# Decoder block: cross-attention, expert mixture, tree-routed feed-forward, self-attention

A Trainium2 kernel in raw Bass, and a series of changes to it. Each change is traced through the code, then its result is given.

The kernel takes eight samples of 128 tokens through a cross-attention, a 16-expert mixture, a second attention, a tree-routed feed-forward net and a self-attention. In the first attention the tensor engine turns normalized x and raised keys into PSUM bank `TA`. The scalar and vector engines store them as `xst` and `kst`, and 32 units (four per sample) produce scores, exponentials and value products. The value rows are kept as three BF16 parts in `vparts`, built in turn by `value_part` on the scalar engine and `value_rest` on the vector engine, which count their steps on `s_vp`. Each engine runs its own unrolled instruction stream, and explicit semaphores order the sharing of SBUF buffers and PSUM banks between engines and, in many places, within one engine.

## The inputs

The reference program's inputs, by name, type and shape:

~~~text
x: float32 [8, 128, 128]
ctx_1024: float32 [8, 120, 128]
mask_BxS2_bk0: bool [8, 120]
L0_xattn_Wv: float32 [8, 8]
L0_xattn_Wk: float32 [8, 8]
L0_xattn_Wq: float32 [8, 8]
L0_xattn_Wo: float32 [128, 128]
L0_xattn_bo: float32 [128]
L0_ffn_shared_up: float32 [2, 64, 128]
L0_ffn_shared_down: float32 [2, 128, 64]
L0_ffn_routed_up: float32 [16, 64, 128]
L0_ffn_routed_down: float32 [16, 128, 64]
L0_ffn_router_w: float32 [16, 128]
L1_xattn_Wq: float32 [128, 128]
L1_xattn_bq: float32 [128]
L1_xattn_Wk: float32 [128, 128]
L1_xattn_bk: float32 [128]
L1_xattn_Wv: float32 [128, 128]
L1_xattn_bv: float32 [128]
L1_xattn_Wo: float32 [128, 128]
L1_xattn_bo: float32 [128]
L1_ffn_q_node_w: float32 [15, 128]
L1_ffn_q_node_b: float32 [15]
L1_ffn_q_w1: float32 [16, 128, 64]
L1_ffn_q_b1: float32 [16, 64]
L1_ffn_q_w2: float32 [16, 64, 128]
L1_ffn_q_b2: float32 [16, 128]
L1_ffn_k_node_w: float32 [15, 128]
L1_ffn_k_node_b: float32 [15]
L1_ffn_k_w1: float32 [16, 128, 64]
L1_ffn_k_b1: float32 [16, 64]
L1_ffn_k_w2: float32 [16, 64, 128]
L1_ffn_k_b2: float32 [16, 128]
L1_ffn_v_node_w: float32 [15, 128]
L1_ffn_v_node_b: float32 [15]
L1_ffn_v_w1: float32 [16, 128, 64]
L1_ffn_v_b1: float32 [16, 64]
L1_ffn_v_w2: float32 [16, 64, 128]
L1_ffn_v_b2: float32 [16, 128]
~~~

## The kernel

This version passes the check below. Parts that the changes do not touch are left out, as marked.

~~~python
from contextlib import ExitStack
import concourse.bass as bass
from concourse import mybir
F32 = mybir.dt.float32
F32R = mybir.dt.float32r
F16 = mybir.dt.float16
BF16 = mybir.dt.bfloat16
U8 = mybir.dt.uint8
ALU = mybir.AluOpType
ACT = mybir.ActivationFunctionType
AX = mybir.AxisListType
B, T, D = 8, 128, 128
S2 = 120
HEADS, HD = 16, 8
BLOCKS, TILES = 4, 4
HALF = B // 2
NT = HALF * T
NK = HALF * S2
UNITS = B * TILES
VCOLS = 3 * HD + 1
EXPERTS, TOPK, PAIRS = 16, 4, 9
NETS, LEAVES, NODES, CHUNKS = 3, 16, 15, 8
UPB = NETS * CHUNKS
SEL = 64
EPS = 1e-5
SCALE = float(D) ** -0.5
NEG = -1e9
RING = 4
LAG0, LAG = 3, 2
CUTS, CUT = 6, 512
CUTS0, CUT0 = 3, 384
BIG = 2.0 ** 100
NORMS = ((0, 0), (0, 1), (1, 0), (1, 1), (2, 0), (3, 0), (2, 1), (3, 1))
C_ID, C_SX, C_BX, C_SK, C_BK, C_PART, C_LEAF, C_END = 0, 128, 129, 130, 131, 132, 135, 151
V_BK, V_BV, V_BQ, V_END = 0, 1, 2, 3
R_BO0, R_BO1, R_NB, R_END = 0, 128, 256, 256 + NETS * NODES
def build(nc: bass.Bass, x, ctx, ctxT, mask, consts, gsel, blockw, woT, up0, down0, router,
          attnw, cols, rows, w1, w2, nodew, leafb, out):
    stack = ExitStack()
    with stack:
        def sb(name, shape, dt=F32):
            return stack.enter_context(nc.sbuf_tensor(name, shape, dt))
        def sem(name):
            return stack.enter_context(nc.semaphore(name))
        bank = [stack.enter_context(nc.psum_tensor(f"bank{i}", [128, 512], F32)) for i in range(8)]
        TA, OUT = bank[0], bank[1]
        SC, SCT = (bank[2], bank[4]), (bank[3], bank[5])
        SIDE0, OTURN = bank[6], bank[7]
        UP, GATE, ACC = (bank[4], bank[5]), (bank[6], bank[3]), bank[7]
        FUP, FACC = bank[4:7], (bank[7], bank[3])
        TURN, SIDE, MIX = bank[0], bank[1], bank[2]
# ... lines 52 to 78 left out
        vareps = sb("vareps", [T, len(NORMS), HALF])
        rstd = sb("rstd", [T, len(NORMS), HALF])
        minushalf = sb("minushalf", [T, HALF])
        xn = sb("xn", [T, HALF, D])
        xnT = sb("xnT", [D, NT])
        xh, xl = sb("xh", [D, 2, NT], F32R), sb("xl", [D, 2, NT], F32R)
        brep = sb("brep", [128, BLOCKS, 128])
        cvo = sb("cvo", [128, 128])
        xrep = sb("xrep", [T, BLOCKS * TILES, 4, HD])
        ring = sb("ring", [128, 2 * RING, NT], F32R)
        acth, actl = ring[:, 0:RING, :], ring[:, RING:2 * RING, :]
        usplit = ring[:, 0:2, :]
        kst = ring[:, 2:4, 0:BLOCKS * S2].rearrange("p i (j k) -> p i j k", j=BLOCKS)
        xst = ring[:, 4:6, :].rearrange("p i (j t) -> p i j t", j=BLOCKS)
        vparts = sb("vparts", [S2, B, HEADS, VCOLS], BF16)
        negmax = sb("negmax", [T, 4, BLOCKS], BF16)
        probs_buf = sb("probs_buf", [128, 3, BLOCKS * T])
        probT = probs_buf[0:S2, :, :]
        probh, probl = sb("probh", [S2, 3, BLOCKS * T], F16), sb("probl", [S2, 3, BLOCKS * T], F16)
        rden = sb("rden", [T, HEADS])
        osum = sb("osum", [T, D])
        onorm = sb("onorm", [T, D])
        onT = sb("onT", [D, T])
# ... lines 102 to 111 left out
        gparts = sb("gparts", [T, HALF, 3, EXPERTS], BF16)
        gT = sb("gT", [48, 2, NT], BF16)
        shared = sb("shared", [128, 8 * NT])
        gated = shared[:, 0:RING * NT].rearrange("p (i t) -> p i t", i=RING)
        gelu = shared[:, 6 * NT:8 * NT].rearrange("p (i t) -> p i t", i=2)
        gsel_f32 = shared[0:48, 0:2 * NT].rearrange("p (c m) -> p c m", c=PAIRS - 1)
        maskf, kT1, vT1, cB = (shared[:, i * B * S2:(i + 1) * B * S2] for i in range(4))
        qkvT = shared[:, 0:NETS * NT].rearrange("p (n t) -> p n t", n=NETS)
        vnat = shared[:, NETS * NT:(NETS + 1) * NT].rearrange("p (b d) -> p b d", b=HALF)
        yT = sb("yT", [D, NT])
        mscale = sb("mscale", [128, B * S2])
        mneg = maskf
        aK = sb("aK", [128, B * S2])
        cmask = sb("cmask", [128, B * S2])
        vo = ctx_sb
        aexp = probs_buf[:, 0, :].rearrange("t (b k) -> t b k", b=HALF)
        apT = probs_buf[:, 1, :].rearrange("t (b k) -> t b k", b=HALF)
        sc1 = probs_buf[:, 2, 0:NK]
        sc2 = sb("sc2", [T, NK])
# ... lines 131 to 169 left out
            sem("attn1_scores"), sem("attn1_step"), sem("attn1_exp"), sem("attn1_pT_psum"), sem("attn1_pT"),
            sem("attn1_out"), sem("x3"))
        s_lb, s_ns, s_tree, s_selrow, s_selp, s_selT = (
            sem("leaf_bias_step"), sem("node_scores"), sem("tree_step"), sem("selrow"), sem("selT_psum"), sem("selT"))
        s_fu, s_fh, s_fl, s_fd, s_net, s_qkv = (
            sem("ffn_up"), sem("ffn_hi"), sem("ffn_lo"), sem("ffn_down"), sem("net_out"), sem("net_taken"))
        s_vb, s_vn, s_ds, s_dm, s_de, s_dpT, s_dT, s_do, s_dr, s_out = (
            sem("v_back"), sem("v_rows"), sem("self_scores"), sem("self_step"), sem("self_exp"), sem("self_pT_psum"),
            sem("self_pT"), sem("self_out"), sem("self_rec"), sem("out_ready"))
        def out_bank(b):
            return TA if b == B - 1 else OTURN
        block = stack.enter_context(nc.Block())
        @block.sync
        def _(sp):
            sp.dma_start(blockw_sb[:, :, :], blockw).then_inc(s_early, 16)
            sp.dma_start(c_sb[:, :], consts).then_inc(s_early, 16)
            sp.dma_start(ctxT_sb[:, :], ctxT).then_inc(s_early, 16)
            sp.dma_start(woT_sb[:, :], woT).then_inc(s_early, 16)
            sp.dma_start(ctx_sb[:, :, :], ctx.rearrange("b s d -> s b d")).then_inc(s_ctx, 16)
            sp.dma_start(staged[:, UP0], up0).then_inc(s_w0, 16)
            sp.dma_start(staged[:, DOWN0], down0).then_inc(s_w0, 16)
            sp.wait_ge(s_lo0, 2 * CUTS0)
            sp.dma_start(staged[:, :], w1).then_inc(s_w1, 16)
            sp.wait_ge(s_lo1, CUTS)
            sp.dma_start(staged[:, :], w2).then_inc(s_w2, 16)
            for b in range(B):
                sp.wait_ge(s_out, b + 1)
                sp.dma_start(out[b, :, :], xres[:, b, :]).then_inc(s_stored, 16)
            sp.wait_ge(s_stored, 16 * B)
        @block.gpsimd
        def _(pool):
            def reciprocal_deviation(k):
                pool.wait_ge(s_mv, k + 1)
                pool.tensor_scalar(vareps[:, k, :], meanvar[:, k, :, 1], EPS, None, ALU.add).then_inc(s_ve, 1)
                pool.wait_ge(s_ve, k + 1)
                pool.tensor_tensor(rstd[:, k, :], vareps[:, k, :], minushalf[:, :], ALU.pow).then_inc(s_rstd, 1)
            def prob_lo(n):
                pool.wait_ge(s_ph, n + 1)
                if n >= 3:
                    pool.wait_ge(s_pv, n - 2)
                pool.tensor_tensor(probl[:, n % 3, :], probT[:, n % 3, :], probh[:, n % 3, :], ALU.subtract).then_inc(s_pl, 1)
            def xlo(k):
                pool.wait_ge(s_xh, k + 1)
                pool.tensor_tensor(xl[:, k % 2, :], xnT[:, :], xh[:, k % 2, :].bitcast(F32), ALU.subtract).then_inc(s_xl, 1)
            def moe_lo(m):
                pool.wait_ge(s_ah, m + 1)
                if m >= RING:
                    pool.wait_ge(s_dn, m - RING + 1)
                src = gated[:, m % RING, :] if m % PAIRS else gelu[:, m % 2, :]
                pool.tensor_tensor(actl[:, m % RING, :], src, acth[:, m % RING, :].bitcast(F32), ALU.subtract
                                   ).then_inc(s_al, 1)
            def w2_lo(k):
                pool.wait_ge(s_hi2, k + 1)
                c = slice(k * CUT, (k + 1) * CUT)
                pool.tensor_tensor(w2l[:, c], staged[:, c], w2h[:, c].bitcast(F32), ALU.subtract).then_inc(s_lo2, 1)
            pool.memset(minushalf[:, :], -0.5).then_inc(s_memset, 1)
            pool.memset(vparts[:, :, :, 3 * HD:VCOLS], 1.0).then_inc(s_memset, 1)
            pool.memset(selrow[:, :, 3, :, :], 0.0).then_inc(s_selzero, 1)
            pool.wait_ge(s_memset, 1)
            reciprocal_deviation(0)
            pool.wait_ge(s_early, 16 * 4)
# ... lines 231 to 273 left out
        def _(act):
# ... lines 275 to 283 left out
            def sign_x(b):
                act.wait_ge(s_xraw, b + 1)
                if b:
                    act.wait_ge(s_xst, b)
                act.activation(usplit[:, 0, :], TA[:, :], ACT.Identity, scale=c_sb[:, C_SX:C_SX + 1]).then_inc(s_xsign, 1)
            def sign_k(b):
                act.wait_ge(s_kraw, b + 1)
                if b:
                    act.wait_ge(s_kst, b)
                act.activation(usplit[:, 1, 0:BLOCKS * S2], TA[:, 0:BLOCKS * S2], ACT.Identity, scale=c_sb[:, C_SK:C_SK + 1]
                               ).then_inc(s_ksign, 1)
            def value_part(k):
                act.wait_ge(s_ctx, 16)
                if k:
                    act.wait_ge(s_vp, 2)
                src = ctx_sb if k == 0 else shared[0:S2, 4 * NT:6 * NT].rearrange("s (b d) -> s b d", b=B)
                act.activation(vparts[:, :, :, k * HD:(k + 1) * HD].rearrange("s b h e -> s (b h) e"),
                               src[:, :, :].rearrange("s b (h e) -> s (b h) e", e=HD), ACT.Copy).then_inc(s_vp, 1)
            def exp_unit(n):
                act.wait_ge(s_sT, n + 1)
                if n >= 3:
                    act.wait_ge(s_pl, n - 2)
                act.activation(probT[:, n % 3, :], SCT[n % 2][0:S2, :], ACT.Exp, scale=SCALE).then_inc(s_p, 1)
            def prob_hi(n):
                act.wait_ge(s_p, n + 1)
                if n >= 3:
                    act.wait_ge(s_pv, n - 2)
                act.activation(probh[:, n % 3, :], probT[:, n % 3, :], ACT.Copy).then_inc(s_ph, 1)
            def turn_out(b):
                act.wait_ge(s_onp, b + 1)
                if b:
                    act.wait_ge(s_y0, b)
                act.activation(onT[:, :], out_bank(b)[:, 0:T], ACT.Copy).then_inc(s_onT, 1)
            def context_product(i):
                act.wait_ge(s_ck, i + 1)
                if i == 0:
                    act.wait_ge(s_gsel, 1)
                    act.wait_ge(s_vp, 4)
                dst, bias = [(kT1, V_BK), (vT1, V_BV), (aK, None), (cB, None)][i // 2]
                h = i % 2
                kw = {} if bias is None else {"bias": cols_sb[:, bias:bias + 1]}
                act.activation(dst[:, h * NK:(h + 1) * NK], SIDE0[:, 0:NK], ACT.Identity, **kw).then_inc(s_ckr, 1)
            def split_x(k):
                q = (0, 1, 3, 5)[k]
                act.wait_ge(s_xnT, q + 1)
                if k >= 2:
                    act.wait_ge(s_up, PAIRS * (k - 1))
                act.activation(xh[:, k % 2, :], xnT[:, :], ACT.Copy).then_inc(s_xh, 1)
            def exp_logits(h):
                act.wait_ge(s_lsh, h + 1)
                act.activation(lexp[:, :, :], lshift[:, :, :], ACT.Exp).then_inc(s_lex, 1)
            def w0_hi(k):
                if k == 0:
                    act.wait_ge(s_w0, 32)
                hi, c = (up0h, down0h)[k // CUTS0], slice(k % CUTS0 * CUT0, (k % CUTS0 + 1) * CUT0)
                act.activation(hi[:, c], staged[:, k * CUT0:(k + 1) * CUT0], ACT.Copy).then_inc(s_hi0, 1)
            def w1_hi(k):
                if k == 0:
                    act.wait_ge(s_w1, 16)
                c = slice(k * CUT, (k + 1) * CUT)
                act.activation(w1h[:, c], staged[:, c], ACT.Copy).then_inc(s_hi1, 1)
            def w2_hi(k):
                if k == 0:
                    act.wait_ge(s_w2, 16)
                c = slice(k * CUT, (k + 1) * CUT)
                act.activation(w2h[:, c], staged[:, c], ACT.Copy).then_inc(s_hi2, 1)
            sign_x(0)
            sign_k(0)
            value_part(0)
            value_part(1)
            for n in range(UNITS):
                b, p = divmod(n, TILES)
                if p == 0 and b >= 2:
                    turn_out(b - 2)
                if p == 0 and b + 1 < B:
                    sign_x(b + 1)
                exp_unit(n)
                prob_hi(n)
                if p == 1 and b + 1 < B:
                    sign_k(b + 1)
                if 2 <= n < 2 + 2 * CUTS0:
                    w0_hi(n - 2)
                if 14 <= n < 14 + CUTS:
                    w1_hi(n - 14)
                if 26 <= n < 26 + CUTS:
                    w2_hi(n - 26)
                if 4 <= n < 12:
                    context_product(n - 4)
                if n == 26:
# ... lines 373 to 376 left out
            def moe_hi(m):
                if m % PAIRS:
                    act.wait_ge(s_ga, m - m // PAIRS)
                else:
                    act.wait_ge(s_ge, m + 1)
                if m >= RING:
                    act.wait_ge(s_dn, m - RING + 1)
                src = gated[:, m % RING, :] if m % PAIRS else gelu[:, m % 2, :]
                act.activation(acth[:, m % RING, :], src, ACT.Copy).then_inc(s_ah, 1)
            def moe_gelu(m):
                act.wait_ge(s_up, m + 1)
# ... lines 388 to 394 left out
            def take_y(h):
                act.wait_ge(s_dn, PAIRS * (h + 1))
                if h:
                    act.wait_ge(s_yb, h)
                act.activation(yT[:, :], ACC[:, :], ACT.Copy).then_inc(s_yT, 1)
            def attn1_exp(h):
                act.wait_ge(s_am, 4 * h + 3)
                if h:
                    act.wait_ge(s_apT, h)
                for i in range(HALF):
                    act.activation(aexp[:, i, 0:S2], sc2[:, i * S2:(i + 1) * S2], ACT.Exp, bias=amax[:, i:i + 1],
                                   accum_out=asum[:, i:i + 1]).then_inc(s_ae, 1)
            def attn1_pT(h):
                act.wait_ge(s_apT, h + 1)
                if h:
                    act.wait_ge(s_av, h)
                act.activation(apT[0:S2, :, :].rearrange("p b t -> p (b t)"), TURN[0:S2, :], ACT.Copy).then_inc(s_aT, 1)
            def ffn_hi(m):
                act.wait_ge(s_fu, m + 1)
                if m >= RING:
                    act.wait_ge(s_fd, m - RING + 1)
                act.activation(acth[:, m % RING, :], FUP[m % 3][:, :], ACT.Relu).then_inc(s_fh, 1)
            def take_net(j):
                act.wait_ge(s_net, j + 1)
                if j == 3:
                    act.wait_ge(s_ds, 1)
                if j == 5:
                    act.wait_ge(s_vb, 1)
                act.activation(qkvT[:, j % 3, :], FACC[j % 2][:, :], ACT.Copy).then_inc(s_qkv, 1)
            def self_exp(h):
                act.wait_ge(s_dm, 2 * h + 2)
                for i in range(HALF):
                    act.activation(aexp[:, i, :], SIDE[:, i * T:(i + 1) * T], ACT.Exp, scale=SCALE, bias=amax[:, i:i + 1],
                                   accum_out=asum[:, i:i + 1]).then_inc(s_de, 1)
            def self_pT(h):
                act.wait_ge(s_dpT, h + 1)
                if h:
                    act.wait_ge(s_do, h)
                act.activation(apT[:, :, :].rearrange("p b t -> p (b t)"), TURN[:, :], ACT.Copy).then_inc(s_dT, 1)
# ... lines 434 to 470 left out
                if k == 22:
                    self_exp(1)
            self_pT(1)
            take_net(5)
        @block.vector
        def _(dve):
            def ln_stats(k):
                l, h = NORMS[k]
                dve.wait_ge(*[(s_x, 16), (s_x1, HALF * (h + 1)), (s_x2, h + 1), (s_x3, HALF * (h + 1))][l])
                for i in range(HALF):
                    dve.bn_stats(stats[:, i, :], xs[l][:, HALF * h + i, :]).then_inc(s_stats, 1)
                dve.wait_ge(s_stats, HALF * (k + 1))
                for i in range(HALF):
                    last = dve.bn_aggr(meanvar[:, k, i, :], stats[:, i, :])
                last.then_inc(s_mv, 1)
            def normalize(k):
                l, h = NORMS[k]
                dve.wait_ge(s_rstd, k + 1)
                if k > 2:
                    dve.wait_ge(s_tp, k - 2)
                for i in range(HALF):
                    dve.tensor_scalar(xn[:, i, :], xs[l][:, HALF * h + i, :], meanvar[:, k, i, 0:1], rstd[:, k, i:i + 1],
                                      ALU.subtract, ALU.mult).then_inc(s_xn, 1)
            def take_xnT(q):
                dve.wait_ge(s_tp, q + 1)
                if q:
                    dve.wait_ge(*[(s_lg, 1), (s_lg, 2), (s_as, 1), (s_ns, 1), (s_as, 2)][q - 1])
                if q in (1, 2, 4):
                    dve.wait_ge(s_xl, {1: 1, 2: 2, 4: 3}[q])
                dve.tensor_copy(xnT[:, :], (SIDE0 if q == 0 else TURN)[:, :]).then_inc(s_xnT, 1)
            def repeat_x(b):
                k, i = divmod(b, HALF)
                dve.wait_ge(s_rstd, k + 1)
                if b:
                    dve.wait_ge(s_xraw, b)
                dve.tensor_scalar(xrep[:, :, :, :],
                                  x0[:, b, :].rearrange("t (g e) -> t g e", e=HD)[:, :, None, :].broadcast_to([T, 16, 4, HD]),
                                  meanvar[:, k, i, 0:1], rstd[:, k, i:i + 1], ALU.subtract, ALU.mult).then_inc(s_xrep, 1)
            def stack_x(b):
                dve.wait_ge(s_xsign, b + 1)
                if b >= 2:
                    dve.wait_ge(s_sT, 4 * b - 4)
                dve.scalar_tensor_tensor(xst[:, b % 2, :, :].rearrange("p j t -> p (j t)"), TA[:, :],
                                         c_sb[:, C_BX:C_BX + 1], usplit[:, 0, :].bitcast(F32), ALU.mult, ALU.add
                                         ).then_inc(s_xst, 1)
            def stack_k(b):
                dve.wait_ge(s_ksign, b + 1)
                if b >= 2:
                    dve.wait_ge(s_sT, 4 * b - 4)
                dve.scalar_tensor_tensor(kst[:, b % 2, :, :].rearrange("p j t -> p (j t)"), TA[:, 0:BLOCKS * S2],
                                         c_sb[:, C_BK:C_BK + 1], usplit[:, 1, 0:BLOCKS * S2].bitcast(F32), ALU.mult, ALU.add
                                         ).then_inc(s_kst, 1)
            def value_rest(k):
                dve.wait_ge(s_vp, 2 * k + 1)
                if k == 0:
                    dve.wait_ge(s_ctx, 16)
                res = shared[0:S2, 4 * NT:6 * NT].rearrange("s (g e) -> s g e", e=HD)
                src = ctx_sb[:, :, :].rearrange("s b (h e) -> s (b h) e", e=HD) if k == 0 else res
                parts = vparts[:, :, :, :].rearrange("s b h v -> s (b h) v")
                dst = res if k == 0 else parts[:, :, 2 * HD:3 * HD]
                dve.tensor_tensor(dst, src, parts[:, :, k * HD:(k + 1) * HD], ALU.subtract).then_inc(s_vp, 1)
            def max_unit(n):
                dve.wait_ge(s_sc, n + 1)
                if n >= 4:
                    dve.wait_ge(s_sT, n - 3)
                dve.tensor_reduce(negmax[:, n % 4, :], SC[n % 2][:, 0:BLOCKS * S2].rearrange("t (j k) -> t j k", k=S2),
                                  AX.X, ALU.max, negate=True).then_inc(s_nm, 1)
            def normalize_out(b):
                O = OUT[:, 0:HEADS * VCOLS].rearrange("t (h v) -> t h v", v=VCOLS)
                dve.wait_ge(s_pv, TILES * (b + 1))
                dve.reciprocal(rden[:, :], O[:, :, 3 * HD]).then_inc(s_rd, 1)
                dve.tensor_reduce(osum[:, :].rearrange("t (h e) -> t h e", e=HD),
                                  O[:, :, 0:3 * HD].rearrange("t h (s e) -> t h e s", s=3), AX.X, ALU.add).then_inc(s_rd, 1)
                dve.wait_ge(s_rd, 2 * b + 2)
                if b:
                    dve.wait_ge(s_onp, b)
                dve.tensor_tensor(onorm[:, :].rearrange("t (h e) -> t h e", e=HD), osum[:, :].rearrange("t (h e) -> t h e", e=HD),
                                  rden[:, :, None].broadcast_to([T, HEADS, HD]), ALU.mult).then_inc(s_on, 1)
            def add_x1(b):
                dve.wait_ge(s_y0, b + 1)
                dve.wait_ge(s_xbo, 1)
                dve.tensor_tensor(xres[:, b, :], out_bank(b)[:, D:2 * D], xres[:, b, :], ALU.add).then_inc(s_x1, 1)
            def mask_scale():
                dve.wait_ge(s_mid, 16 * 6)
                dve.wait_ge(s_gsel, 1)
                dve.tensor_scalar(mscale[:, :], mask_u8[:, :], SCALE, None, ALU.mult).then_inc(s_mk, 1)
            def mask_negative():
                dve.tensor_scalar(mneg, mask_u8[:, :], -NEG, NEG, ALU.mult, ALU.add).then_inc(s_mk, 1)
            def mask_bias_scale():
                dve.wait_ge(s_ckr, 8)
                dve.wait_ge(s_mk, 2)
                dve.tensor_tensor(cmask[:, :], cB, mscale[:, :], ALU.mult).then_inc(s_mk, 1)
            def mask_bias_add():
                dve.wait_ge(s_mk, 3)
                dve.tensor_tensor(cmask[:, :], cmask[:, :], mneg, ALU.add).then_inc(s_mk, 1)
            def take_vo(h):
                dve.wait_ge(s_ck, 9 + h)
                dve.tensor_tensor(vo[:, HALF * h:HALF * (h + 1), :], SIDE0[0:S2, :].rearrange("s (b d) -> s b d", d=D),
                                  rows_sb[0:S2, None, R_BO1:R_BO1 + D].broadcast_to([S2, HALF, D]), ALU.add).then_inc(s_vo, 1)
            def gate_start(h):
                L = (SIDE0 if h == 0 else MIX)[:, 0:HALF * EXPERTS].rearrange("t (b e) -> t b e", e=EXPERTS)
# ... lines 572 to 596 left out
            def four_largest(g0):
                dve.wait_ge(s_gstep, g0 + 4)
                for i in range(HALF):
                    dve.max(top8[:, i, :], probs[:, i, :]).then_inc(s_gstep, 1)
                dve.wait_ge(s_gstep, g0 + 8)
                dve.memset(top8[:, :, TOPK:8], -1.0).then_inc(s_gstep, 1)
            def gate_off_top(g0):
                dve.wait_ge(s_gstep, g0 + 9)
                for i in range(HALF):
                    dve.match_replace(rest[:, i, :], top8[:, i, :], probs[:, i, :], 0.0).then_inc(s_gstep, 1)
                dve.wait_ge(s_gstep, g0 + 13)
                dve.tensor_tensor(gate[:, :, :], probs[:, :, :], rest[:, :, :], ALU.subtract).then_inc(s_gstep, 1)
# ... lines 609 to 619 left out
            def take_gateT(h):
                dve.wait_ge(s_gTp, h + 1)
                dve.tensor_copy(gT[:, h, :], (SIDE0 if h == 0 else MIX)[0:48, :].bitcast(BF16)[:, 0:NT]).then_inc(s_gT, 1)
            def moe_gated(m):
                r = m - m // PAIRS - 1
                dve.wait_ge(s_ge, m + 1)
                dve.wait_ge(s_gb, r + 1)
                if m >= RING:
                    dve.wait_ge(s_al, m - RING + 1)
                dve.tensor_tensor(gated[:, m % RING, :], gelu[:, m % 2, :], GATE[r % 2][:, :], ALU.mult).then_inc(s_ga, 1)
            def add_x2(h):
                dve.wait_ge(s_yb, h + 1)
                half = xres[:, HALF * h:HALF * (h + 1), :].rearrange("t b d -> t (b d)")
                dve.tensor_tensor(half, TURN[:, :], half, ALU.add).then_inc(s_x2, 1)
# ... lines 634 to 671 left out
            def leaf_down():
                dve.wait_ge(s_lb, 7)
                dve.tensor_copy(ldown[:, :, :], scomb[:, :, 64:192]).then_inc(s_lb, 1)
            def leaf_up(a):
                dve.tensor_tensor(lup[:, a, :, :], scomb[:, a, None, 0:64].broadcast_to([128, LEAVES, 64]),
                                  c_sb[:, C_LEAF:C_LEAF + LEAVES, None].broadcast_to([128, LEAVES, 64]), ALU.mult
                                  ).then_inc(s_lb, 1)
            def route(h):
# ... lines 680 to 688 left out
                dve.tensor_copy(lev[1][:, :, 1], right[:, :, 0]).then_inc(s_tree, 1)
                dve.tensor_scalar(lev[1][:, :, 0], right[:, :, 0], -1.0, 1.0, ALU.mult, ALU.add).then_inc(s_tree, 1)
                for d in range(1, 4):
                    n = 2 ** d
                    dve.wait_ge(s_tree, t0 + 2 + 2 * d)
                    kids = lev[d + 1][:, :, :].rearrange("t g (n two) -> t g n two", two=2)
                    dve.tensor_tensor(kids[:, :, :, 1], lev[d][:, :, :], right[:, :, n - 1:2 * n - 1], ALU.mult).then_inc(s_tree, 1)
                    dve.wait_ge(s_tree, t0 + 3 + 2 * d)
                    dve.tensor_tensor(kids[:, :, :, 0], lev[d][:, :, :], kids[:, :, :, 1], ALU.subtract).then_inc(s_tree, 1)
                dve.wait_ge(s_tree, t0 + 10)
                leaf = lev[4][:, :, :].rearrange("t (b n) l -> t b n l", b=HALF)
                if h:
                    dve.wait_ge(s_selp, h)
                dve.tensor_scalar(selrow[:, :, 0:3, 0, :], leaf, -1.0, 1.0, ALU.mult, ALU.add).then_inc(s_tree, 1)
                for s in (1, 2, 3):
                    last = dve.tensor_copy(selrow[:, :, 0:3, s, :], leaf)
                last.then_inc(s_selrow, 1)
            def take_selT(h):
                dve.wait_ge(s_selp, h + 1)
                dve.tensor_copy(selT[:, h, :, :], SIDE[:, :].bitcast(BF16).rearrange("p (a t) -> p a t", a=2)).then_inc(s_selT, 1)
            def ffn_lo(m):
                dve.wait_ge(s_fh, m + 1)
                if m >= RING:
                    dve.wait_ge(s_fd, m - RING + 1)
                dve.scalar_tensor_tensor(actl[:, m % RING, :], FUP[m % 3][:, :], 0.0, acth[:, m % RING, :].bitcast(F32),
                                         ALU.max, ALU.subtract).then_inc(s_fl, 1)
            def self_v(h):
                dve.wait_ge(s_vb, h + 1)
                if h:
                    dve.wait_ge(s_do, h)
                dve.tensor_copy(vnat[:, :, :].rearrange("t b d -> t (b d)"), TURN[:, :]).then_inc(s_vn, 1)
            def self_max(h):
                dve.wait_ge(s_ds, h + 1)
                dve.tensor_reduce(dmax[:, :], SIDE[:, :].rearrange("t (b k) -> t b k", k=T), AX.X, ALU.max).then_inc(s_dm, 1)
                dve.wait_ge(s_dm, 2 * h + 1)
                dve.tensor_scalar(amax[:, :], dmax[:, :], -SCALE, None, ALU.mult).then_inc(s_dm, 1)
            def self_rec(h):
                dve.wait_ge(s_de, HALF * (h + 1))
                dve.reciprocal(arec[:, :], asum[:, :]).then_inc(s_dr, 1)
            def self_out(h):
                dve.wait_ge(s_dr, h + 1)
                dve.wait_ge(s_do, h + 1)
                for i in range(HALF):
                    b = HALF * h + i
                    dve.scalar_tensor_tensor(xres[:, b, :], MIX[:, i * T:(i + 1) * T], arec[:, i:i + 1], xres[:, b, :],
                                             ALU.mult, ALU.add).then_inc(s_out, 1)
            ln_stats(0)
            dve.wait_ge(s_fold, 2)
            dve.tensor_copy(brep[:, :, :].rearrange("p j (t c e) -> p (j t) c e", t=TILES, c=4),
                            OUT[:, 0:D].rearrange("p (g e) -> p g e", e=HD)[:, :, None, :].broadcast_to([128, 16, 4, HD])
                            ).then_inc(s_brep, 1)
            dve.tensor_copy(cvo[:, :], OUT[:, D:2 * D]).then_inc(s_cvo, 1)
            repeat_x(0)
            stack_x(0)
            stack_k(0)
            ln_stats(1)
            value_rest(0)
            value_rest(1)
            repeat_x(1)
            for n in range(UNITS):
                b, p = divmod(n, TILES)
                max_unit(n)
                if p == 0 and b + 1 < B:
                    stack_x(b + 1)
                if p == 1 and b >= 2:
                    add_x1(b - 2)
                if p == 2 and b + 1 < B:
                    stack_k(b + 1)
                if p == 2 and b:
                    normalize_out(b - 1)
                if p == 3 and b + 2 < B:
                    repeat_x(b + 2)
# ... lines 761 to 865 left out
        def _(pe):
            def split_product(dst, w, x_, w_cols, first, last):
                (wh, wl), (x_hi, x_lo) = w, x_
                pe.matmul(dst, wl[:, w_cols], x_hi, start=first, stop=False)
                pe.matmul(dst, wh[:, w_cols], x_lo, start=False, stop=False)
                return pe.matmul(dst, wh[:, w_cols], x_hi, start=False, stop=last)
            def turn_x(b):
                pe.wait_ge(s_xrep, b + 1)
                if b:
                    pe.wait_ge(s_kst, b)
                rep = xrep[:, :, :, :].rearrange("t g c e -> t (g c e)")
                for j in range(BLOCKS):
                    last = pe.transpose(TA[:, j * T:(j + 1) * T], rep[:, j * 128:(j + 1) * 128], ident)
                last.then_inc(s_xraw, 1)
            def raise_k(b):
                pe.wait_ge(s_brep, 1)
                pe.wait_ge(s_xst, b + 1)
                for j in range(BLOCKS):
                    last = pe.matmul(TA[:, j * S2:(j + 1) * S2], brep[:, j, :], ctxT_sb[:, b * S2:(b + 1) * S2],
                                     start=True, stop=True)
                last.then_inc(s_kraw, 1)
            def keys(p, j, b):
                return kst[32 * p:32 * p + 32, b % 2, j, :]
            def queries(p, j, b):
                return xst[32 * p:32 * p + 32, b % 2, j, :]
            def scores(n):
                b, p = divmod(n, TILES)
                pe.wait_ge(s_xst, b + 1)
                pe.wait_ge(s_kst, b + 1)
                if n >= 2:
                    pe.wait_ge(s_nm, n - 1)
                for j in range(BLOCKS):
                    last = pe.matmul(SC[n % 2][:, j * S2:(j + 1) * S2], queries(p, j, b), keys(p, j, b), start=True, stop=True,
                                     tile_position=(32 * p, 0))
                last.then_inc(s_sc, 1)
            def scoresT(n):
                b, p = divmod(n, TILES)
                pe.wait_ge(s_nm, n + 1)
                if n >= 2:
                    pe.wait_ge(s_p, n - 1)
                for j in range(BLOCKS):
                    pe.matmul(SCT[n % 2][0:S2, j * T:(j + 1) * T], negmax[:, n % 4, j:j + 1].broadcast_to([T, S2]), idb[:, :],
                              start=(j == 0), stop=False, skip_group_check=True)
                for j in range(BLOCKS):
                    last = pe.matmul(SCT[n % 2][0:S2, j * T:(j + 1) * T], keys(p, j, b), queries(p, j, b),
                                     start=False, stop=True, tile_position=(32 * p, 0), skip_group_check=True)
                last.then_inc(s_sT, 1)
            def values(n):
                b, p = divmod(n, TILES)
                pe.wait_ge(s_ph, n + 1)
                pe.wait_ge(s_pl, n + 1)
                if n == 0:
                    pe.wait_ge(s_vp, 4)
                    pe.wait_ge(s_memset, 2)
                    pe.wait_ge(s_cvo, 1)
                if p == 0 and b:
                    pe.wait_ge(s_rd, 2 * b)
                for j in range(BLOCKS):
                    h = BLOCKS * j + p
                    dst = OUT[:, h * VCOLS:(h + 1) * VCOLS]
                    pe.matmul(dst, probl[:, n % 3, j * T:(j + 1) * T], vparts[:, b, h, :], start=True, stop=False)
                    last = pe.matmul(dst, probh[:, n % 3, j * T:(j + 1) * T], vparts[:, b, h, :], start=False, stop=True)
                last.then_inc(s_pv, 1)
            def turn_out(b):
                pe.wait_ge(s_on, b + 1)
                if b == B - 1:
                    pe.wait_ge(s_kst, B)
                elif b:
                    pe.wait_ge(s_x1, b)
                pe.transpose(out_bank(b)[:, 0:T], onorm[:, :], ident).then_inc(s_onp, 1)
            def project_out(b):
                pe.wait_ge(s_onT, b + 1)
                pe.matmul(out_bank(b)[:, D:2 * D], onT[:, :], cvo[:, :], start=True, stop=True).then_inc(s_y0, 1)
            def context_product(i):
                h = i % 2
                if i:
                    pe.wait_ge(s_ckr, i)
                lhsT, rhs = [(attnw_sb[:, 1, :], ctxT_sb), (attnw_sb[:, 2, :], ctxT_sb), (attnw_sb[:, 0, :], kT1),
                             (cols_sb[:, V_BQ:V_BQ + 1].broadcast_to([128, 128]), kT1)][i // 2]
                pe.matmul(SIDE0[:, 0:NK], lhsT, rhs[:, h * NK:(h + 1) * NK], start=True, stop=True).then_inc(s_ck, 1)
            def context_values(h):
                pe.wait_ge(s_ckr, 8)
# ... lines 948 to 954 left out
            def turn_xn(q):
                pe.wait_ge(s_xn, HALF * (q + 1))
                pe.wait_ge(*[(s_vo, 2), (s_x1, B), (s_xnT, 2), (s_aT, 1), (s_xnT, 4), (s_aT, 2)][q])
                for i in range(HALF):
                    last = pe.transpose((SIDE0 if q == 0 else TURN)[:, i * T:(i + 1) * T], xn[:, i, :], ident)
                last.then_inc(s_tp, 1)
            def logits(h):
                pe.wait_ge(s_xnT, h + 1)
                for i in range(HALF):
                    last = pe.matmul((SIDE0 if h == 0 else MIX)[:, i * EXPERTS:(i + 1) * EXPERTS], xnT[:, i * T:(i + 1) * T],
                                     router_sb[:, :], start=True, stop=True)
                last.then_inc(s_lg, 1)
            def gateT(h):
                pe.wait_ge(s_gp, h + 1)
                for i in range(HALF):
                    last = pe.transpose((SIDE0 if h == 0 else MIX)[0:48, :].bitcast(BF16)[:, i * T:(i + 1) * T],
                                        gparts[:, i, :, :].rearrange("t s e -> t (s e)"), idb[:, :])
                last.then_inc(s_gTp, 1)
# ... lines 973 to 988 left out
            def moe_down(m):
                h, c = divmod(m, PAIRS)
                pe.wait_ge(s_al, m + 1)
                if c == 0:
                    pe.wait_ge(*((s_yT, h) if h else (s_x1, B - 1)))
                split_product(ACC[:, :], (down0h, down0l), (acth[:, m % RING, :], actl[:, m % RING, :]),
                              slice(c * 128, (c + 1) * 128), c == 0, c == PAIRS - 1).then_inc(s_dn, 1)
            def turn_y(h):
                pe.wait_ge(s_yT, h + 1)
                pe.wait_ge(s_xnT, 2 * h + 2)
                for i in range(HALF):
                    last = pe.transpose(TURN[:, i * T:(i + 1) * T], yT[:, i * T:(i + 1) * T], ident)
                last.then_inc(s_yb, 1)
# ... lines 1002 to 1010 left out
            def attn1_pT(h):
                pe.wait_ge(s_ae, HALF * (h + 1))
                for i in range(HALF):
                    last = pe.transpose(TURN[0:S2, i * T:(i + 1) * T], aexp[:, i, 0:S2], ident)
                last.then_inc(s_apT, 1)
# ... lines 1016 to 1038 left out
            def net_rows(net):
                return slice(SEL * (net % 2), SEL * (net % 2) + SEL), net // 2
            def ffn_up(m):
# ... lines 1042 to 1057 left out
                pe.matmul(up_[:, :], lup[rows_, a, 2 * c:2 * c + 2, :].rearrange("r l e -> r (l e)"), selT[rows_, h, a, :],
                          start=False, stop=True).then_inc(s_fu, 1)
            def ffn_down(m):
                h, k = divmod(m, UPB)
# ... lines 1062 to 1068 left out
                if c == 0:
                    pe.wait_ge(*((s_qkv, j - 1) if j >= 2 else (s_yT, 2) if j == 0 else (s_ga, 2 * (PAIRS - 1))))
                split_product(acc[:, :], (w2h, w2l), (acth[:, m % RING, :], actl[:, m % RING, :]), slice(k * 128, (k + 1) * 128),
                              c == 0, False).then_inc(s_fd, 1)
                if c == CHUNKS - 1:
                    pe.matmul(acc[:, :], ldown[rows_, a, :], selT[rows_, h, a, :], start=False, stop=True).then_inc(s_net, 1)
            def self_turn_v(h):
                pe.wait_ge(s_qkv, NETS * (h + 1))
                pe.wait_ge(*((s_dT, 2) if h else (s_xnT, 6)))
                for i in range(HALF):
                    last = pe.transpose(TURN[:, i * T:(i + 1) * T], qkvT[:, 2, i * T:(i + 1) * T], ident)
                last.then_inc(s_vb, 1)
            def self_scores(h):
                pe.wait_ge(s_qkv, NETS * h + 2)
                pe.wait_ge(*((s_de, HALF) if h else (s_selT, 2)))
                for i in range(HALF):
                    last = pe.matmul(SIDE[:, i * T:(i + 1) * T], qkvT[:, 0, i * T:(i + 1) * T], qkvT[:, 1, i * T:(i + 1) * T],
                                     start=True, stop=True)
                last.then_inc(s_ds, 1)
            def self_pT(h):
                pe.wait_ge(s_de, HALF * (h + 1))
                pe.wait_ge(s_vn, 1)
                for i in range(HALF):
                    last = pe.transpose(TURN[:, i * T:(i + 1) * T], aexp[:, i, :], ident)
                last.then_inc(s_dpT, 1)
            def self_values(h):
                pe.wait_ge(s_dT, h + 1)
                pe.wait_ge(s_vn, h + 1)
                pe.wait_ge(*((s_out, HALF) if h else (s_x3, B)))
                for i in range(HALF):
                    last = pe.matmul(MIX[:, i * T:(i + 1) * T], apT[:, i, :], vnat[:, i, :], start=True, stop=True)
                last.then_inc(s_do, 1)
            pe.wait_ge(s_early, 16 * 4)
            pe.matmul(OUT[:, 0:D], blockw_sb[:, 1, :], blockw_sb[:, 0, :], start=True, stop=True).then_inc(s_fold, 1)
            pe.matmul(OUT[:, D:2 * D], blockw_sb[:, 2, :], woT_sb[:, :], start=True, stop=True).then_inc(s_fold, 1)
            turn_x(0)
            raise_k(0)
            scores(0)
            pe.wait_ge(s_idb, 1)
            for n in range(UNITS):
                b, p = divmod(n, TILES)
                if p == 0 and b + 1 < B:
                    turn_x(b + 1)
                if n + 1 < UNITS:
                    scores(n + 1)
                scoresT(n)
# ... lines 1115 to 1133 left out
            pe.wait_ge(s_lo0, 2 * CUTS0)
            pe.wait_ge(s_nm, UNITS)
            pe.wait_ge(s_p, UNITS)
            for m in range(2 * PAIRS + LAG0):
# ... lines 1138 to 1264 left out
def kernel(**inputs):
# ... lines 1266 to 1271 left out
    for name, a in _layout(inputs).items():
        arrays[f"in_{name}_dram"] = a
        args.append(nc.dram_tensor(f"in_{name}_dram", a.shape, _mybir.dt.from_np(a.dtype), kind="ExternalInput").ap())
    args.append(nc.dram_tensor("out_0_dram", (B, T, D), _mybir.dt.from_np(_np.dtype("float32")), kind="ExternalOutput").ap())
# ... lines 1276 to 1279 left out
~~~

## The check

Each version is built for the chip and then run in the instruction-level simulator with its race detector on. The run must end, and the outputs must be finite and agree with the reference within bounds. A version can fail by a data race (a PSUM bank conflict among them), a semaphore race, a deadlock, NaN or inf, wrong values, a read of memory that it has not written, or a refusal by the build. The simulator fills memory that was never written with NaN and refuses most reads of bytes that still belong to an earlier tile.

## Change 1, to the kernel above

~~~diff
--- before.py
+++ after.py
@@ -25,6 +25,7 @@
 EPS = 1e-5
 SCALE = float(D) ** -0.5
 NEG = -1e9
+WARM = 2
 RING = 4
 LAG0, LAG = 3, 2
 CUTS, CUT = 6, 512
@@ -176,6 +177,8 @@
         s_vb, s_vn, s_ds, s_dm, s_de, s_dpT, s_dT, s_do, s_dr, s_out = (
             sem("v_back"), sem("v_rows"), sem("self_scores"), sem("self_step"), sem("self_exp"), sem("self_pT_psum"),
             sem("self_pT"), sem("self_out"), sem("self_rec"), sem("out_ready"))
+        def key_bank(b):
+            return TA if b else OTURN
         def out_bank(b):
             return TA if b == B - 1 else OTURN
         block = stack.enter_context(nc.Block())
@@ -290,7 +293,7 @@
                 act.wait_ge(s_kraw, b + 1)
                 if b:
                     act.wait_ge(s_kst, b)
-                act.activation(usplit[:, 1, 0:BLOCKS * S2], TA[:, 0:BLOCKS * S2], ACT.Identity, scale=c_sb[:, C_SK:C_SK + 1]
+                act.activation(usplit[:, 1, 0:BLOCKS * S2], key_bank(b)[:, 0:BLOCKS * S2], ACT.Identity, scale=c_sb[:, C_SK:C_SK + 1]
                                ).then_inc(s_ksign, 1)
             def value_part(k):
                 act.wait_ge(s_ctx, 16)
@@ -347,10 +350,9 @@
                     act.wait_ge(s_w2, 16)
                 c = slice(k * CUT, (k + 1) * CUT)
                 act.activation(w2h[:, c], staged[:, c], ACT.Copy).then_inc(s_hi2, 1)
+            value_part(0)
+            sign_k(0)
             sign_x(0)
-            sign_k(0)
-            value_part(0)
-            value_part(1)
             for n in range(UNITS):
                 b, p = divmod(n, TILES)
                 if p == 0 and b >= 2:
@@ -359,6 +361,8 @@
                     sign_x(b + 1)
                 exp_unit(n)
                 prob_hi(n)
+                if n == 0:
+                    value_part(1)
                 if p == 1 and b + 1 < B:
                     sign_k(b + 1)
                 if 2 <= n < 2 + 2 * CUTS0:
@@ -477,6 +481,8 @@
             def ln_stats(k):
                 l, h = NORMS[k]
                 dve.wait_ge(*[(s_x, 16), (s_x1, HALF * (h + 1)), (s_x2, h + 1), (s_x3, HALF * (h + 1))][l])
+                if k:
+                    dve.wait_ge(s_mv, k)
                 for i in range(HALF):
                     dve.bn_stats(stats[:, i, :], xs[l][:, HALF * h + i, :]).then_inc(s_stats, 1)
                 dve.wait_ge(s_stats, HALF * (k + 1))
@@ -517,7 +523,7 @@
                 dve.wait_ge(s_ksign, b + 1)
                 if b >= 2:
                     dve.wait_ge(s_sT, 4 * b - 4)
-                dve.scalar_tensor_tensor(kst[:, b % 2, :, :].rearrange("p j t -> p (j t)"), TA[:, 0:BLOCKS * S2],
+                dve.scalar_tensor_tensor(kst[:, b % 2, :, :].rearrange("p j t -> p (j t)"), key_bank(b)[:, 0:BLOCKS * S2],
                                          c_sb[:, C_BK:C_BK + 1], usplit[:, 1, 0:BLOCKS * S2].bitcast(F32), ALU.mult, ALU.add
                                          ).then_inc(s_kst, 1)
             def value_rest(k):
@@ -733,21 +739,21 @@
                     dve.scalar_tensor_tensor(xres[:, b, :], MIX[:, i * T:(i + 1) * T], arec[:, i:i + 1], xres[:, b, :],
                                              ALU.mult, ALU.add).then_inc(s_out, 1)
             ln_stats(0)
+            ln_stats(1)
             dve.wait_ge(s_fold, 2)
             dve.tensor_copy(brep[:, :, :].rearrange("p j (t c e) -> p (j t) c e", t=TILES, c=4),
                             OUT[:, 0:D].rearrange("p (g e) -> p g e", e=HD)[:, :, None, :].broadcast_to([128, 16, 4, HD])
                             ).then_inc(s_brep, 1)
             dve.tensor_copy(cvo[:, :], OUT[:, D:2 * D]).then_inc(s_cvo, 1)
             repeat_x(0)
+            stack_k(0)
+            repeat_x(1)
             stack_x(0)
-            stack_k(0)
-            ln_stats(1)
-            value_rest(0)
-            value_rest(1)
-            repeat_x(1)
             for n in range(UNITS):
                 b, p = divmod(n, TILES)
                 max_unit(n)
+                if n < 2:
+                    value_rest(n)
                 if p == 0 and b + 1 < B:
                     stack_x(b + 1)
                 if p == 1 and b >= 2:
@@ -872,6 +878,7 @@
             def turn_x(b):
                 pe.wait_ge(s_xrep, b + 1)
                 if b:
+                    pe.wait_ge(s_xst, b)
                     pe.wait_ge(s_kst, b)
                 rep = xrep[:, :, :, :].rearrange("t g c e -> t (g c e)")
                 for j in range(BLOCKS):
@@ -879,9 +886,10 @@
                 last.then_inc(s_xraw, 1)
             def raise_k(b):
                 pe.wait_ge(s_brep, 1)
-                pe.wait_ge(s_xst, b + 1)
+                if b:
+                    pe.wait_ge(s_xst, b + 1)
                 for j in range(BLOCKS):
-                    last = pe.matmul(TA[:, j * S2:(j + 1) * S2], brep[:, j, :], ctxT_sb[:, b * S2:(b + 1) * S2],
+                    last = pe.matmul(key_bank(b)[:, j * S2:(j + 1) * S2], brep[:, j, :], ctxT_sb[:, b * S2:(b + 1) * S2],
                                      start=True, stop=True)
                 last.then_inc(s_kraw, 1)
             def keys(p, j, b):
~~~

The first sample's raised keys move from `TA` to `OTURN`, the prologues are reordered, `value_part(1)` and `value_rest` move into the unit loop, and waits are added to `ln_stats` and `turn_x`. Two things are to be checked: whether every write of `OTURN` and `TA` follows the reads of their earlier contents, and whether the `s_vp` chain reaches 4 without a cycle through `exp_unit(0)` and `max_unit(1)`.

`raise_k(0)` writes `OTURN`; `sign_k(0)` and then `stack_k(0)` read it, and `stack_k(0)` raises `s_kst` to 1. `scores(0)` waits for that on the tensor queue, ahead of `turn_out(0)`, the next writer of `OTURN`. In `TA`, `turn_x(b)` waits for `s_xst` and `s_kst` at b, and `raise_k(b)` for b of 1 or more waits for `s_xst` at b + 1. Each `stack_` call follows its `sign_` call, so both readers are finished before every overwrite.

`value_part(0)` brings `s_vp` to 1. `max_unit(0)` needs only `scores(0)`, and `value_rest(0)` behind it makes 2. `value_part(1)` stands behind `exp_unit(0)`, which needs `scoresT(0)`, which needs `s_nm` at 1 from `max_unit(0)`; it makes 3.

Between `value_rest(0)` and `max_unit(1)` stands `stack_x(1)`, fed by `turn_x(1)` and by `sign_x(1)`, which precedes `exp_unit(0)`. `max_unit(1)` needs `scores(1)`, issued before `scoresT(0)`. `value_rest(1)` then makes 4, and no link of this chain waits for `values`.

`ln_stats(1)` now follows `ln_stats(0)` at once, and its added wait for `s_mv` at 1, raised by the last `bn_aggr` of `ln_stats(0)`, keeps its `bn_stats` from overwriting `stats` before that read.

Verdict: it passes the check.

Result: the version passed the check.

## Change 2, on top of change 1

~~~diff
--- before.py
+++ after.py
@@ -25,7 +25,7 @@
 EPS = 1e-5
 SCALE = float(D) ** -0.5
 NEG = -1e9
-WARM = 2
+WARM = 0
 RING = 4
 LAG0, LAG = 3, 2
 CUTS, CUT = 6, 512
@@ -908,9 +908,11 @@
                 last.then_inc(s_sc, 1)
             def scoresT(n):
                 b, p = divmod(n, TILES)
-                pe.wait_ge(s_nm, n + 1)
                 if n >= 2:
                     pe.wait_ge(s_p, n - 1)
+                for _ in range(WARM):
+                    pe.matmul(SCT[n % 2][:, :], xst[:, b % 2, 0, :], xst[:, b % 2, :, :].rearrange("p j t -> p (j t)"), start=True, stop=True)
+                pe.wait_ge(s_nm, n + 1)
                 for j in range(BLOCKS):
                     pe.matmul(SCT[n % 2][0:S2, j * T:(j + 1) * T], negmax[:, n % 4, j:j + 1].broadcast_to([T, S2]), idb[:, :],
                               start=(j == 0), stop=False, skip_group_check=True)
@@ -1109,8 +1111,8 @@
             pe.wait_ge(s_early, 16 * 4)
             pe.matmul(OUT[:, 0:D], blockw_sb[:, 1, :], blockw_sb[:, 0, :], start=True, stop=True).then_inc(s_fold, 1)
             pe.matmul(OUT[:, D:2 * D], blockw_sb[:, 2, :], woT_sb[:, :], start=True, stop=True).then_inc(s_fold, 1)
+            raise_k(0)
             turn_x(0)
-            raise_k(0)
             scores(0)
             pe.wait_ge(s_idb, 1)
             for n in range(UNITS):
~~~

`raise_k(0)` is issued before `turn_x(0)`, and `scoresT` waits for `s_p` before `s_nm`, with a `WARM` loop of zero passes between. Two things are to be checked: whether the three engines' prologues can finish with `raise_k(0)` first, and whether the first write of `SCT[n % 2]` still follows both the `exp_unit` read that frees it and the `max_unit` that fills `negmax`.

`raise_k(0)` waits only for `s_brep` at 1, from the copy into `brep`, and `turn_x(0)` only for `s_xrep` at 1, from `repeat_x(0)`. The vector engine issues both before its first wait for a `sign_` call, in `stack_k(0)`. The two writes go to `OTURN` and `TA`, so neither needs the other's readers. The scalar engine takes `value_part(0)`, then `sign_k(0)` on `s_kraw`, then `sign_x(0)` on `s_xraw`. These release `stack_k(0)` and `stack_x(0)`, with `repeat_x(1)` between them needing `s_xraw` at 1. `scores(0)` then finds `s_xst` and `s_kst` at 1, and all three prologues end.

In `scoresT`, `for _ in range(WARM)` with `WARM = 0` issues no matmul. The first write of `SCT[n % 2]` is the `negmax` product, which stands after both waits. `s_p` at n - 1 counts `exp_unit(n - 2)`, the last reader of that bank, and `s_nm` at n + 1 counts `max_unit(n)`, the writer of `negmax[:, n % 4, :]`. With nothing issued between them, the order of the two waits does not matter.

Verdict: it passes the check.

Result: the version passed the check.

## Change 3, on top of change 1

~~~diff
--- before.py
+++ after.py
@@ -25,7 +25,7 @@
 EPS = 1e-5
 SCALE = float(D) ** -0.5
 NEG = -1e9
-WARM = 2
+WARM = 1
 RING = 4
 LAG0, LAG = 3, 2
 CUTS, CUT = 6, 512
@@ -481,8 +481,6 @@
             def ln_stats(k):
                 l, h = NORMS[k]
                 dve.wait_ge(*[(s_x, 16), (s_x1, HALF * (h + 1)), (s_x2, h + 1), (s_x3, HALF * (h + 1))][l])
-                if k:
-                    dve.wait_ge(s_mv, k)
                 for i in range(HALF):
                     dve.bn_stats(stats[:, i, :], xs[l][:, HALF * h + i, :]).then_inc(s_stats, 1)
                 dve.wait_ge(s_stats, HALF * (k + 1))
@@ -908,9 +906,14 @@
                 last.then_inc(s_sc, 1)
             def scoresT(n):
                 b, p = divmod(n, TILES)
-                pe.wait_ge(s_nm, n + 1)
                 if n >= 2:
                     pe.wait_ge(s_p, n - 1)
+                if n == 0:
+                    pe.wait_ge(s_vp, 4)
+                    pe.wait_ge(s_memset, 2)
+                for _ in range(WARM):
+                    pe.matmul(SCT[n % 2][:, 0:HEADS * VCOLS], idb[0:S2, :], vparts[:, 0, :, :].rearrange("s h v -> s (h v)"), start=True, stop=True)
+                pe.wait_ge(s_nm, n + 1)
                 for j in range(BLOCKS):
                     pe.matmul(SCT[n % 2][0:S2, j * T:(j + 1) * T], negmax[:, n % 4, j:j + 1].broadcast_to([T, S2]), idb[:, :],
                               start=(j == 0), stop=False, skip_group_check=True)
@@ -1109,8 +1112,8 @@
             pe.wait_ge(s_early, 16 * 4)
             pe.matmul(OUT[:, 0:D], blockw_sb[:, 1, :], blockw_sb[:, 0, :], start=True, stop=True).then_inc(s_fold, 1)
             pe.matmul(OUT[:, D:2 * D], blockw_sb[:, 2, :], woT_sb[:, :], start=True, stop=True).then_inc(s_fold, 1)
+            raise_k(0)
             turn_x(0)
-            raise_k(0)
             scores(0)
             pe.wait_ge(s_idb, 1)
             for n in range(UNITS):
~~~

`scoresT` gains one extra matmul per unit over `vparts`, with `s_vp` and `s_memset` waits at `n == 0`; `ln_stats` loses its `s_mv` wait, and `raise_k(0)` goes first. Two things are to be checked: whether `bn_stats` overwrites `stats` only after the preceding `bn_aggr` has read it, and whether `s_vp` can reach 4 before `scoresT(0)` issues its first matmul.

`stats` is one buffer of `HALF` = 4 slots. `ln_stats(0)` issues four `bn_stats`, waits for `s_stats` at 4 and issues four `bn_aggr`, of which only the last has an increment, `s_mv`. `ln_stats(1)` follows at once, and its `s_x` wait at 16 is already met. Its first `bn_stats` writes `stats[:, 0, :]`, which the first `bn_aggr` reads, yet the last completion awaited is that of the fourth `bn_stats`. The Trainium skill's VectorE page denies that the DRAIN after every DVE op is a data-visibility fence, and here no semaphore orders the write after the read: a data race on `stats`.

There is a second fault. `scoresT(0)` waits for `s_vp` at 4. `value_part(0)` and `value_rest(0)` give 2. The third step, `value_part(1)`, stands behind `exp_unit(0)`, which waits for `s_sT` at 1 from `scoresT(0)`, and `value_rest(1)` waits for the third. The count stays at 2 and the circle closes.

The race is met first, because `ln_stats(1)` precedes the copy into `brep`, without which `scores(0)` and so `scoresT(0)` cannot start.

Verdict: it fails with a data race.

Result: the version failed with a data race.

~~~text
RaceCondition: Single-core race (core 0)
WRITE(stats) without proper synchronization with prior op READ(stats) which is DVE instruction #5, but this WRITE is only synchronized with DVE instructions through #4.
Prior Instruction I-936 : DVE BNStatsAggregate wait:S[stats]>=4 out=[dt.float32@meanvar_set:[[64, 128], [1, 2]]] in=[dt.float32@stats_set:[[24, 128], [1, 6]]] 
Current Instruction I-941 : DVE BNStats wait:S[x_loaded]>=16 out=[dt.float32@stats_set:[[24, 128], [1, 6]]] in=[dt.float32@x0_set+512:[[1024, 128], [1, 128]]]  update:S[stats]++1
~~~
